# A change to a kernel

A Trainium2 kernel in raw Bass. Each change is traced through the code before it is run; then its result is given, and at the end why.

## The inputs

From the reference program:

~~~python
kernel_name = 'mk_metaformer_d1_conv_nhwc256_r4_212c16'
~~~

The reference program's inputs, by name, type and shape:

~~~text
x: float32 [8, 16, 16, 64]
L0_conv_w_in: float32 [64, 64]
L0_conv_b_in: float32 [64]
L0_conv_dw_kernel: float32 [3, 3, 1, 64]
L0_conv_dw_bias: float32 [64]
L0_conv_ln_gamma: float32 [64]
L0_conv_ln_beta: float32 [64]
L0_conv_w_off: float32 [64, 144]
L0_conv_b_off: float32 [144]
L0_conv_w_mask: float32 [64, 72]
L0_conv_b_mask: float32 [72]
L0_conv_w_out: float32 [64, 64]
L0_conv_b_out: float32 [64]
L0_ffn_Wr: float32 [64, 8]
L0_ffn_br: float32 [8]
L0_ffn_ln_g: float32 [8, 64]
L0_ffn_ln_b: float32 [8, 64]
L0_ffn_W1: float32 [8, 64, 256]
L0_ffn_b1: float32 [8, 256]
L0_ffn_W2: float32 [8, 256, 64]
L0_ffn_b2: float32 [8, 64]
~~~

## The kernel

This version passes the check below. Parts that the changes do not touch are left out, as marked.

~~~python
from contextlib import ExitStack
import concourse.bass as bass
from concourse import mybir
F32 = mybir.dt.float32
F16 = mybir.dt.float16
ALU = mybir.AluOpType
ACT = mybir.ActivationFunctionType
AX = mybir.AxisListType
P = 128
B, H, W, C = 8, 16, 16, 64
G, K2 = 8, 9
GC = C // G
Q = G // 2
S = G * K2
TILES = B * H * W // P
PAIRS = B // 2
TP = TILES // PAIRS
HW = H * W
CELLS, LOC = 4, 5
KC = H * CELLS
NV = GC * 2 * LOC
NP = Q * K2
TR = 4
NG = NP // TR
PB = 6
NBK = NP // PB
WC = 3
SC = S // WC
E, HID = 8, 256
HC = HID // P
HR = 4
DR = 3
W_SCALE = 2.0 ** 8
V_SCALE = 2.0 ** 6
Z_SCALE = 2.0 ** 8
W1_SCALE = 2.0 ** 6
X_SCALE = 2.0 ** 6
LINKS = 41
BR = 33
NR = 97
PE_AT = {"samples_t": 1, "project_out": 3, "router_t": 9, "router": 11, "experts_t": 12, "outputs_t": 28,
         "input_t": 4, "convolve": 6, "project_in": 7, "conv_t": 14, "offsets": 16,
         "expert_in": [18, 19, 20, 21, 22, 23, 24, 25] + [26, 27, 28, 29, 30, 31, 32, 33],
         "expert_out": [21, 21, 22, 23, 24, 25, 26, 27] + [30, 30, 31, 31, 32, 33, 34, 35],
         "bias_1": [2, 4, 6, 8]}
ACT_AT = {"samples_out": 2, "z_out": 10, "router_exp": 16, "zn_out": 13, "outputs_out": 27,
          "pad_image": 5, "block_diagonal": 8, "conv_gelu": 15, "tap_exp": 20, "hat_x_abs": 21, "hat_x": 21,
          "hidden": [20, 20, 21, 22, 23, 24, 25, 26] + [27, 28, 29, 30, 31, 32, 33, 34],
          "row_abs": [23, 25, 27, 30], "row_hat": [24, 26, 28, 31], "row_high": [24, 26, 29, 32],
          "w1_high": [9, 11, 13],
          "row_abs_0": [-1, -1, 4, 12], "row_hat_0": [-1, -1, 5, 13], "row_high_0": [-1, -1, 6, 14]}
DVE_AT = {"input_moments": 0, "input_norm": 2, "input_low": 4, "conv_moments": 5, "image_low": 7, "conv_norm": 8, "coordinates": 12,
          "cells": 13, "row_distance": [14, 15, 16, 17], "tap_weights": 18,
          "residual": 3, "inner_norm": 5, "zn_norm": 7, "zn_low": 9, "route": 9, "expert_weights": 11, "combine": 19,
          "row_distance_0": [-1, -1, -1, 3], "bias_1": [2, 3, 4, 6], "w1_scale": 6, "w1_low": 9}
POOL_AT = {"rstd0": 1, "rstd1": 5, "rstd2": 2, "rstd3": 3, "hat_low": [8, 9, 10, 11],
           "hat_low_0": [-1, 1, 3, 6]}
TAP_SUM_AT = [2, 3, 4, 5]
def first(i):
    return isinstance(i, int) and i == 0
def last(i):
    return isinstance(i, int) and i == PAIRS - 1
CI = {}
_at = 0
for _name, _n in (("ident", P), ("ubase", S), ("vbase", 2 * S), ("pix", H), ("loc", LOC), ("thr", CELLS - 1),
                  ("before", E * E), ("mhalf", 4)):
    CI[_name] = (_at, _at + _n)
    _at += _n
NCONST = _at
def build(nc, x, affine, taps, biases, vectors, W1, b1, W2, b2, table, out):
    x_d = x.rearrange("b h w c -> (b h w) c").rearrange("(t p) c -> p t c", p=P)
    out_d = out.rearrange("b h w c -> (b h w) c").rearrange("(t p) c -> p t c", p=P)
    with ExitStack() as ctx:
        def sb(name, shape, dtype=F32):
            return ctx.enter_context(nc.sbuf_tensor(name, shape, dtype))
        def bank(name):
            return ctx.enter_context(nc.psum_tensor(name, [P, 512], F32))
        def sem(name):
            return ctx.enter_context(nc.semaphore(name))
        const = sb("const", [P, NCONST])
        x_tok = sb("x_tok", [P, TILES, C])
        aff = sb("aff", [C + 1, 2 * C + 3 * S + E])
        w_in_s = aff[0:C, 0:C]
        w_out_s = aff[:, C:2 * C]
        w_om = aff[:, 2 * C:2 * C + 3 * S]
        w_r = aff[:, 2 * C + 3 * S:]
        dw_high = sb("dw_high", [P, K2, C], F16)
        dw_low = sb("dw_low", [C, K2, C], F16)
        w_in_high = sb("w_in_high", [P, C], F16)
        w_in_low = sb("w_in_low", [C, C], F16)
        bias_raw = sb("bias_raw", [1, 2, C])
        bias = sb("bias", [BR, 2, C], F16)
        ones = sb("ones", [BR, P], F16)
        inside = sb("inside", [BR, H, CELLS], F16)
        vec = sb("vec", [C, 2 + E + E * (C + 1)])
        gam = vec[:, 0:1]
        bet = vec[:, 1:2]
        lng_t = vec[:, 2:2 + E]
        lnb_col = vec[:, 2 + E:].rearrange("c (e m) -> c e m", e=E)
        w1_high = sb("w1_high", [P, E * HID], F16)
        w1_low = sb("w1_low", [NR, E * HID], F16)
        w2_s = sb("w2_s", [P, E * HC, C])
        b2_bc = sb("b2_bc", [P, E * C])
        ident = const[:, CI["ident"][0]:CI["ident"][1]]
        before = const[:, CI["before"][0]:CI["before"][1]]
        mhalf = const[:, CI["mhalf"][0]:CI["mhalf"][1]]
        pix = const[:, CI["pix"][0]:CI["pix"][1]].unsqueeze(1)
        loc = const[:, CI["loc"][0]:CI["loc"][1]].unsqueeze(1)
        thr = const[:, CI["thr"][0]:CI["thr"][1]].unsqueeze(1)
        ubase = const[:, CI["ubase"][0]:CI["ubase"][1]].rearrange("p (q k g) -> p q k g", q=Q, g=2)
        vbase = [const[:, CI["vbase"][0] + h * S:CI["vbase"][0] + (h + 1) * S]
                 .rearrange("p (q k g) -> p q k g", q=Q, g=2) for h in range(2)]
        ln_sum = [sb(f"ln_sum{n}", [P, TP]) for n in range(4)]
        ln_mean = [sb(f"ln_mean{n}", [P, TP]) for n in range(4)]
        ln_ss = [sb(f"ln_ss{n}", [P, TP]) for n in range(4)]
        ln_var = [sb(f"ln_var{n}", [P, TP]) for n in range(4)]
        ln_rstd = [sb(f"ln_rstd{n}", [P, TP]) for n in range(4)]
        ln_xc = [sb(f"ln_xc{n}", [P, TP, C]) for n in range(4)]
        ln_sq = sb("ln_sq", [P, TP, C])
        x_in = sb("x_in", [P, TP, C])
        xn = sb("xn", [P, TP, C])
        xpad = sb("xpad", [P, 3, 2, H + 2, W], F16)
        x1n = sb("x1n", [P, TP, C])
        x1_t = sb("x1_t", [C + 1, TP * P])
        v_hi = sb("v_hi", [P, B, Q, GC, 2, LOC], F16)
        v_lo = sb("v_lo", [P, B, Q, GC, 2, LOC], F16)
        u = sb("u", [P, TP, S])
        v = sb("v", [P, TP, S])
        mx = sb("mx", [P, TP, G])
        es = sb("es", [P, TP, S])
        ex = es
        esum = sb("esum", [P, TP * Q, 2])
        rsum = sb("rsum", [P, TP * Q, 2])
        mask = es[:].rearrange("p t s -> p (t s)")
        past = sb("past", [P, TP * S, CELLS + 1])
        cell = sb("cell", [P, TP * S])
        uloc = cell
        dl = sb("dl", [P, TP * S, LOC])
        dv = [sb(f"dv{r}", [P, S, H]) for r in range(DR)]
        onehot = sb("onehot", [P, 2, TP * S, CELLS])
        hat_y = sb("hat_y", [P, 2, TP * S, H])
        hat_part = hat_y[:].rearrange("p o s y -> p o (s y)").bitcast(F16).rearrange("p o (n h) -> p o n h", h=2)
        wx = sb("wx", [P, 2, TP * NP, 2 * LOC])
        wk = [sb(f"wk{r}", [P, SC, H, CELLS]) for r in range(2)]
        wk_t = [sb(f"wk_t{r}", [P, TR, P]) for r in range(3)]
        prod = [sb(f"prod{r}", [P, NP, GC, 2 * LOC]) for r in range(2)]
        dw_bc, dw_h, dw_l = (prod[0][:, :, :, :].rearrange("p n c l -> p (n c l)")[:, i * K2 * C:(i + 1) * K2 * C]
                             .rearrange("p (k c) -> p k c", c=C) for i in range(3))
        samp = sb("samp", [P, TP, G, GC])
        samp_t = sb("samp_t", [C + 1, TP * P])
        x2 = sb("x2", [P, TP, C])
        out_s = x_tok
        z = sb("z", [P, TP, C])
        zn = sb("zn", [P, TP, C])
        z_t = samp_t
        zn_both = sb("zn_both", [P, TP * P], F16)
        zn_high = sb("zn_high", [NR, TP * P], F16)
        lg = sb("lg", [P, TP, E])
        lmax = sb("lmax", [P, TP])
        le = sb("le", [P, TP, E])
        lx = sb("lx", [P, TP, E])
        cmp_gt = sb("cmp_gt", [P, TP, E, E])
        cmp_eq = sb("cmp_eq", [P, TP, E, E])
        rank = sb("rank", [P, TP, E])
        rank_eq = sb("rank_eq", [P, TP, E])
        top = sb("top", [P, TP, E])
        ptop = sb("ptop", [P, TP, E])
        psm = sb("psm", [P, TP])
        prs = sb("prs", [P, TP])
        wexp = sb("wexp", [P, TP, E])
        h_all = sb("h_all", [P, HR, HC, 2 * P])
        h_t = [h_all[:, r, :, :] for r in range(HR)]
        w1_raw = h_all[0:C, :, :, :].rearrange("p r a n -> p (r a n)")
        bias_1 = h_all[C:C + 1, :, :, :].rearrange("p r a n -> p (r a n)")
        y_sb = sb("y_sb", [P, E // 2, 2 * P])
        yb = sb("yb", [P, 2 * E, C])
        ysum = sb("ysum", [P, 2, C])
        tr_ps = [bank(f"tr_ps{r}") for r in range(2)]
        ga_ps = [bank(f"ga_ps{r}") for r in range(2)]
        m_ps = [bank(f"m_ps{r}") for r in range(4)]
        s_x = sem("s_x")
# ... lines 182 to 199 left out
        s_xhi = sem("s_xhi")
        s_xpad = sem("s_xpad")
        s_conv = sem("s_conv")
        s_vps = sem("s_vps")
        s_vblk = sem("s_vblk")
# ... lines 205 to 250 left out
        N_X, N_TAB, N_WA, N_WD = 16, 16, 16 * 4, 16 * 4
        block = ctx.enter_context(nc.Block())
        @block.sync
        def _(sp):
# ... lines 255 to 260 left out
            sp.dma_start(w1_raw, W1).then_inc(s_wd, 16)
            sp.dma_start(bias_1, b1).then_inc(s_wd, 16)
            sp.dma_start(w2_s[:].rearrange("p a c -> p (a c)"), W2).then_inc(s_wd, 16)
            sp.dma_start(b2_bc[:], b2.to_broadcast([P, E * C])).then_inc(s_wd, 16)
# ... lines 265 to 269 left out
        def _(pool):
# ... lines 271 to 288 left out
            def rstd(n, count):
                pool.wait_ge(s_var[n], count)
                pool.tensor_tensor(ln_rstd[n][:], ln_var[n][:], mhalf, ALU.pow).then_inc(s_rstd[n], 1)
            def hat_low(a, t):
                pool.wait_ge(s_haty, TP * a + t + 1)
                words = hat_part[:, bass.ds(a % 2, 1), t * (S * H):(t + 1) * (S * H), :]
                pool.tensor_tensor(words[:, :, :, 0].rearrange("p o n -> p (o n)"), dv[t % DR][:].rearrange("p s y -> p (s y)"),
                                   words[:, :, :, 1].rearrange("p o n -> p (o n)"), ALU.subtract).then_inc(s_hlo, 1)
            def body(j, has_a, has_d):
                for c in range(TP * WC):
# ... lines 299 to 304 left out
                    pool.tensor_tensor(wk[c % 2][:],
# ... lines 306 to 309 left out
                                       ALU.mult).then_inc(s_wk, 1)
                    if c == POOL_AT["rstd0"] and has_a:
                        rstd(0, j + 2)
                    if c == POOL_AT["rstd2"] and has_d:
                        rstd(2, j)
                    if c == POOL_AT["rstd1"] and has_a:
                        rstd(1, j + 2)
                    if c == POOL_AT["rstd3"] and has_d:
                        rstd(3, j)
                    for t in range(TP):
                        if first(j) and c == POOL_AT["hat_low_0"][t]:
                            hat_low(0, t)
                        if has_a and c == POOL_AT["hat_low"][t]:
                            hat_low(j + 1, t)
            rstd(1, 1)
            hat_low(0, 0)
            body(0, True, False)
            with pool.Fori(1, PAIRS - 1) as j:
# ... lines 328 to 332 left out
        def _(dve):
            chain = [0, 0]
            def link(ins):
                chain[1] += 1
                ins.then_inc(s_chain, 1)
                dve.wait_ge(s_chain, chain[0] + chain[1])
            def moments(n, src, eps, read=None):
                link(dve.tensor_reduce(ln_sum[n][:], src, axis=AX.X, op=ALU.add))
                link(dve.tensor_scalar(ln_mean[n][:], ln_sum[n][:], 1.0 / C, None, ALU.mult))
                ins = dve.tensor_tensor(ln_xc[n][:], src, ln_mean[n][:].unsqueeze(2).to_broadcast([P, TP, C]), ALU.subtract)
                if read is None:
                    link(ins)
                else:
                    ins.then_inc(read[0], 1)
                    dve.wait_ge(read[0], read[1])
                link(dve.tensor_tensor(ln_sq[:], ln_xc[n][:], ln_xc[n][:], ALU.mult))
                link(dve.tensor_reduce(ln_ss[n][:], ln_sq[:], axis=AX.X, op=ALU.add))
                dve.tensor_scalar(ln_var[n][:], ln_ss[n][:], 1.0 / C, eps, ALU.mult, ALU.add).then_inc(s_var[n], 1)
            def normalise(n, dst, count, done):
                dve.wait_ge(s_rstd[n], count)
                dve.tensor_tensor(dst, ln_xc[n][:], ln_rstd[n][:].unsqueeze(2).to_broadcast([P, TP, C]),
                                  ALU.mult).then_inc(done, 1)
            def input_moments(a):
                link(dve.tensor_copy(x_in[:], x_tok[:, bass.ds(a * TP, TP), :]))
                moments(0, x_in[:], 1e-6)
            def input_low(a):
                dve.wait_ge(s_xhi, a + 1)
                src = m_ps[0][0:C, :].rearrange("c (i y x) -> c i y x", i=2, y=H)
                for dx in range(3):
                    lo, hi = max(0, 1 - dx), min(W, W + 1 - dx)
                    ins = dve.tensor_tensor(xpad[C:P, dx, :, 1:H + 1, lo:hi], src[:, :, :, lo + dx - 1:hi + dx - 1],
                                            xpad[0:C, dx, :, 1:H + 1, lo:hi], ALU.subtract)
                ins.then_inc(s_xpad, 1)
            def conv_moments(a):
                dve.wait_ge(s_conv, a + 1)
                moments(1, m_ps[2][:, 0:TP * C].rearrange("p (t c) -> p t c", c=C), 1e-6 * X_SCALE ** 2, (s_conv_rd, a + 1))
            def om_tile(t):
                return m_ps[2 + t // 2][:, 256 * (t % 2):256 * (t % 2) + 3 * S]
            def image_low(a):
                dve.wait_ge(s_vblk, a + 1)
                for i in range(2):
                    for g in range(2):
                        src = m_ps[3 - 3 * i][g * KC:(g + 1) * KC, 0:LOC * C].rearrange("p (l q g c) -> p g q c l", l=LOC, q=Q, g=2)
                        lo, hi = (v[g * KC:(g + 1) * KC, bass.ds(2 * a + i, 1), :, :, g, :]
                                  .rearrange("p o q c l -> p (o q) c l") for v in (v_lo, v_hi))
                        ins = dve.tensor_tensor(lo, src[:, g, :, :, :], hi, ALU.subtract)
                ins.then_inc(s_vlo, 1)
# ... lines 380 to 409 left out
            def row_distance(a, t):
                if t >= DR or not first(a):
                    dve.wait_ge(s_hlo, TP * a + (t - DR if t >= DR else 0) + (1 if t >= DR else 0))
                dve.tensor_tensor(dv[t % DR][:], v[:, t, :].unsqueeze(2).to_broadcast([P, S, H]),
                                  pix.to_broadcast([P, S, H]), ALU.subtract).then_inc(s_dv, 1)
            def tap_weights(a):
                dve.wait_ge(s_ex, a + 1)
                exv = ex[:].rearrange("p t (q k g) -> p (t q) k g", q=Q, g=2)
                link(dve.tensor_reduce(esum[:], exv.rearrange("p q k g -> p q g k"), axis=AX.X, op=ALU.add))
                link(dve.reciprocal(rsum[:], esum[:]))
                link(dve.tensor_tensor(mask.rearrange("p (q k g) -> p q k g", k=K2, g=2), exv,
                                       rsum[:].unsqueeze(2).to_broadcast([P, TP * Q, K2, 2]), ALU.mult))
                dve.wait_ge(s_hx, a + 1)
                dve.tensor_tensor(wx[:, bass.ds(a % 2, 1), :, :].rearrange("p o n (g l) -> p (o n g) l", l=LOC),
                                  dl[:], mask.unsqueeze(2).to_broadcast([P, TP * S, LOC]),
                                  ALU.mult).then_inc(s_wx, 1)
            def weigh(j, t, n):
                dve.wait_ge(s_ga, j * (TP * NG) + t * NG + -(-(n + 1) * PB // TR))
                dve.tensor_tensor(
                    prod[t % 2][:, n * PB:(n + 1) * PB, :, :],
                    ga_ps[n % 2][:, 0:PB * NV].rearrange("p (n c l) -> p n c l", n=PB, c=GC),
                    wx[:, bass.ds(j % 2, 1), t * NP + n * PB:t * NP + (n + 1) * PB, :].rearrange("p o n l -> p (o n) l")
                    .unsqueeze(2).to_broadcast([P, PB, GC, 2 * LOC]), ALU.mult).then_inc(s_ga_rd, 1)
            def tap_sum(j, t, q):
                dve.wait_ge(s_ga_rd, j * (TP * NBK) + t * NBK + TAP_SUM_AT[q] + 1)
                if t == 0 and q == 0 and not first(j):
                    dve.wait_ge(s_sT, j)
                ins = dve.tensor_reduce(
                    samp[:, t, 2 * q:2 * q + 2, :],
                    prod[t % 2][:, q * K2:(q + 1) * K2, :, :].rearrange("p k c (g l) -> p g c k l", g=2),
                    axis=AX.XY, op=ALU.add)
                if t == TP - 1 and q == Q - 1:
                    ins.then_inc(s_samp, 1)
            def add_bias_1(q):
                n = slice(q * 512, (q + 1) * 512)
                dve.wait_ge(s_lnb_ps, q + 1)
                dve.tensor_tensor(bias_1[:, n], m_ps[1][C:C + 1, :], bias_1[:, n], ALU.add).then_inc(s_bias, 1)
            def scale_w1():
                dve.wait_ge(s_lnb_ps, HR)
                for e in range(E):
                    ins = dve.tensor_scalar(w1_raw[:, e * HID:(e + 1) * HID], w1_raw[:, e * HID:(e + 1) * HID],
                                            lng_t[:, e:e + 1], W1_SCALE, ALU.mult, ALU.mult)
                ins.then_inc(s_w1s, 1)
            def low_w1():
                dve.wait_ge(s_w1h, 3)
                dve.wait_ge(s_bias, HR)
                dve.tensor_tensor(w1_low[0:C, :], w1_raw, w1_high[0:C, :], ALU.subtract)
                dve.scalar_tensor_tensor(w1_low[NR - 1:NR, :], bias_1, W1_SCALE, w1_low[C:C + 1, :],
                                         ALU.mult, ALU.subtract).then_inc(s_w1, 1)
            def residual(d, weighed=None):
                dve.wait_ge(s_proj, d + 1)
                if last(d):
                    dve.wait_ge(s_out, 2 * d)
                else:
                    dve.wait_ge(s_ga_rd, weighed)
                dve.tensor_tensor(x2[:], m_ps[1][:, 0:TP * C].rearrange("p (t c) -> p t c", c=C),
                                  x_tok[:, bass.ds(d * TP, TP), :], ALU.add).then_inc(s_x2, 1)
                dve.wait_ge(s_x2, d + 1)
                moments(2, x2[:], 1e-5)
            def inner_norm(d):
                normalise(2, z[:], d + 1, s_z)
                dve.wait_ge(s_z, d + 1)
                moments(3, z[:], 1e-5)
            def zn_low(d):
                dve.wait_ge(s_znt, d + 1)
                dve.scalar_tensor_tensor(zn_both[C:P, :], m_ps[0][0:C, :], Z_SCALE, zn_both[0:C, :],
                                         ALU.mult, ALU.subtract).then_inc(s_znl, 1)
# ... lines 477 to 495 left out
            def expert_weights(d):
                dve.wait_ge(s_lx, d + 1)
                link(dve.tensor_tensor(ptop[:], lx[:], top[:], ALU.mult))
                link(dve.tensor_reduce(psm[:], ptop[:], axis=AX.X, op=ALU.add))
                link(dve.reciprocal(prs[:], psm[:]))
                link(dve.tensor_tensor(wexp[:], ptop[:], prs[:].unsqueeze(2).to_broadcast([P, TP, E]), ALU.mult))
            def combine(d, i):
                dve.wait_ge(s_yt, 2 * d + i + 1)
                for t in range(2):
                    ins = dve.tensor_tensor(yb[:, t * E:(t + 1) * E, :],
                                            m_ps[2 + t][:, :].rearrange("p (e c) -> p e c", c=C),
                                            b2_bc[:].rearrange("p (e c) -> p e c", c=C), ALU.add)
                ins.then_inc(s_y_rd, 1)
                dve.wait_ge(s_y_rd, 2 * d + i + 1)
                wv = wexp[:, 2 * i:2 * i + 2, :].rearrange("p t e -> p (t e)").unsqueeze(2)
                link(dve.tensor_tensor(yb[:], yb[:],
                                       wv.to_broadcast([P, 2 * E, C]), ALU.mult))
                link(dve.tensor_reduce(ysum[:], yb[:].rearrange("p (t e) c -> p t c e", e=E), axis=AX.X, op=ALU.add))
                dve.tensor_tensor(out_s[:, bass.ds(d * TP + 2 * i, 2), :], ysum[:], x2[:, 2 * i:2 * i + 2, :], ALU.add).then_inc(s_out, 1)
            def body(j, has_a, has_d):
                dve.wait_ge(s_wx, j + 1)
                for m in range(TP * NBK):
                    if has_a:
                        if m == DVE_AT["input_moments"]:
                            input_moments(j + 1)
                        if m == DVE_AT["input_norm"]:
                            normalise(0, xn[:], j + 2, s_xn)
                        if m == DVE_AT["input_low"]:
                            input_low(j + 1)
                        if m == DVE_AT["conv_moments"]:
                            conv_moments(j + 1)
                        if m == DVE_AT["image_low"]:
                            image_low(j + 1)
                        if m == DVE_AT["conv_norm"]:
                            normalise(1, x1n[:], j + 2, s_x1n)
                        if m == DVE_AT["coordinates"]:
                            coordinates(j + 1)
                        if m == DVE_AT["cells"]:
                            cells(j + 1)
                        for t in range(TP):
                            if m == DVE_AT["row_distance"][t]:
                                row_distance(j + 1, t)
                            if first(j) and m == DVE_AT["row_distance_0"][t]:
                                row_distance(0, t)
                        if m == DVE_AT["tap_weights"]:
                            tap_weights(j + 1)
                    if has_d:
                        if m == DVE_AT["residual"]:
                            residual(j - 1, j * (TP * NBK) + m)
                        if m == DVE_AT["inner_norm"]:
                            inner_norm(j - 1)
                        if m == DVE_AT["zn_norm"]:
                            normalise(3, zn[:], j, s_zn)
                        if m == DVE_AT["zn_low"]:
                            zn_low(j - 1)
                        if m == DVE_AT["route"]:
                            route(j - 1)
                        if m == DVE_AT["expert_weights"]:
                            expert_weights(j - 1)
                        if m == DVE_AT["combine"]:
                            combine(j - 1, 0)
                    if first(j):
                        for q in range(HR):
                            if m == DVE_AT["bias_1"][q]:
                                add_bias_1(q)
                        if m == DVE_AT["w1_scale"]:
                            scale_w1()
                        if m == DVE_AT["w1_low"]:
                            low_w1()
                    weigh(j, m // NBK, m % NBK)
                    for q in range(Q):
                        if m % NBK == TAP_SUM_AT[q]:
                            tap_sum(j, m // NBK, q)
                if has_d:
                    combine(j - 1, 1)
            dve.wait_ge(s_x, N_X)
            input_moments(0)
            dve.wait_ge(s_tab, N_TAB)
            dve.wait_ge(s_wa, N_WA)
            dve.tensor_scalar(dw_h, dw_bc, X_SCALE, None, ALU.mult)
            dve.tensor_scalar(w_in_s, w_in_s, V_SCALE, None, ALU.mult)
            dve.tensor_scalar(bias_raw[:, 0, :], bias_raw[:, 0, :], X_SCALE, None, ALU.mult)
            link(dve.tensor_scalar(bias_raw[:, 1, :], bias_raw[:, 1, :], V_SCALE, None, ALU.mult))
            for half in range(2):
                rows = slice(half * C, (half + 1) * C)
                dve.tensor_tensor(dw_high[rows, :, :], ident[rows, rows].unsqueeze(1).to_broadcast([C, K2, C]),
                                  dw_h[rows, :, :], ALU.mult)
                dve.tensor_copy(w_in_high[rows, :], w_in_s)
            dve.wait_ge(s_zero, 1)
            link(dve.tensor_copy(bias[0:1, :, :], bias_raw[:]))
            dve.tensor_tensor(dw_l[0:C, :, :], ident[0:C, 0:C].unsqueeze(1).to_broadcast([C, K2, C]),
                              dw_h[0:C, :, :], ALU.mult)
            dve.tensor_tensor(w_in_low[:], w_in_s, w_in_high[0:C, :], ALU.subtract)
            link(dve.tensor_tensor(bias[BR - 1:BR, :, :], bias_raw[:], bias[0:1, :, :], ALU.subtract))
            dve.tensor_tensor(dw_low[:], dw_l[0:C, :, :], dw_high[0:C, :, :], ALU.subtract).then_inc(s_dwd, 1)
            normalise(0, xn[:], 1, s_xn)
            input_low(0)
            conv_moments(0)
            dve.wait_ge(s_zero, 2)
            image_low(0)
            normalise(1, x1n[:], 1, s_x1n)
            coordinates(0)
            row_distance(0, 0)
            cells(0)
            row_distance(0, 1)
            tap_weights(0)
            row_distance(0, 2)
            body(0, True, False)
            before_loop, chain[1] = chain[1], 0
            with dve.Fori(1, PAIRS - 1) as j:
                chain[0] = (j - 1) * LINKS + before_loop
                body(j, True, True)
            assert chain[1] == LINKS, chain[1]
            chain[0], chain[1] = before_loop + (PAIRS - 2) * LINKS, 0
            body(PAIRS - 1, False, True)
            residual(PAIRS - 1)
            inner_norm(PAIRS - 1)
            normalise(3, zn[:], PAIRS, s_zn)
            zn_low(PAIRS - 1)
            route(PAIRS - 1)
            expert_weights(PAIRS - 1)
            combine(PAIRS - 1, 0)
            combine(PAIRS - 1, 1)
        @block.scalar
        def _(act):
            act.wait_ge(s_zero, 1)
            act.wait_ge(s_wa, N_WA)
            def pad_image(a):
                act.wait_ge(s_xnT, a + 1)
                if not first(a):
                    act.wait_ge(s_vps, a)
                src = m_ps[0][0:C, :].rearrange("c (i y x) -> c i y x", i=2, y=H)
                for dx in range(3):
                    lo, hi = max(0, 1 - dx), min(W, W + 1 - dx)
                    ins = act.copy(xpad[0:C, dx, :, 1:H + 1, lo:hi], src[:, :, :, lo + dx - 1:hi + dx - 1])
                ins.then_inc(s_xhi, 1)
            def block_diagonal(a):
                act.wait_ge(s_vps, a + 1)
                for i in range(2):
                    for g in range(2):
                        src = m_ps[3 - 3 * i][g * KC:(g + 1) * KC, 0:LOC * C].rearrange("p (l q g c) -> p g q c l", l=LOC, q=Q, g=2)
                        ins = act.copy(v_hi[g * KC:(g + 1) * KC, bass.ds(2 * a + i, 1), :, :, g, :]
                                       .rearrange("p o q c l -> p (o q) c l"), src[:, g, :, :, :])
                ins.then_inc(s_vblk, 1)
            def conv_gelu(a):
                act.wait_ge(s_x1nT, a + 1)
                act.activation(x1_t[0:C, :], m_ps[0][0:C, :], ACT.Gelu, bias=bet, scale=gam).then_inc(s_x1t, 1)
            def tap_exp(a):
                act.wait_ge(s_es, a + 1)
                act.activation(ex[:], es[:], ACT.Exp).then_inc(s_ex, 1)
            def hat_x_abs(a):
                act.wait_ge(s_dl, a + 1)
                act.activation(dl[:], dl[:], ACT.Abs).then_inc(s_absl, 1)
            def hat_x(a):
                act.wait_ge(s_absl, a + 1)
                act.activation(dl[:], dl[:], ACT.Relu, bias=1.0 / (W_SCALE * V_SCALE), scale=-1.0 / (W_SCALE * V_SCALE)).then_inc(s_hx, 1)
            def row_abs(a, t):
                act.wait_ge(s_dv, a * TP + t + 1)
                act.activation(dv[t % DR][:], dv[t % DR][:], ACT.Abs).then_inc(s_absv, 1)
            def row_hat(a, t):
                act.wait_ge(s_absv, a * TP + t + 1)
                act.activation(dv[t % DR][:], dv[t % DR][:], ACT.Relu, bias=W_SCALE, scale=-W_SCALE).then_inc(s_hat, 1)
            def row_high(a, t):
                act.wait_ge(s_hat, a * TP + t + 1)
                if t == 0 and not first(a):
                    act.wait_ge(s_wk, (a - 1) * (TP * WC))
                act.copy(hat_part[:, bass.ds(a % 2, 1), t * (S * H):(t + 1) * (S * H), 1].rearrange("p o n -> p (o n)"),
                         dv[t % DR][:].rearrange("p s y -> p (s y)")).then_inc(s_haty, 1)
            def samples_out(d):
                act.wait_ge(s_sT, d + 1)
                act.copy(samp_t[0:C, :], m_ps[1][0:C, :]).then_inc(s_st, 1)
            def z_out(d):
                act.wait_ge(s_zT, d + 1)
                act.copy(z_t[0:C, :], m_ps[1][0:C, :]).then_inc(s_zt, 1)
            def zn_out(d):
                act.wait_ge(s_znT, d + 1)
                act.activation(zn_high[0:C, :], m_ps[0][0:C, :], ACT.Copy, scale=Z_SCALE)
                act.activation(zn_both[0:C, :], m_ps[0][0:C, :], ACT.Copy, scale=Z_SCALE).then_inc(s_znt, 1)
            def router_exp(d):
                act.wait_ge(s_le, d + 1)
                act.activation(lx[:], le[:], ACT.Exp).then_inc(s_lx, 1)
            def hidden(d, n):
                act.wait_ge(s_h, d * (2 * E) + n + 1)
                if n >= HR or last(d):
                    act.wait_ge(s_y_mm, d * (2 * E) + n - HR + 1)
                act.activation(h_t[n % HR][:].rearrange("p a n -> p (a n)"), m_ps[n % 2][:, :], ACT.Gelu,
                               scale=1.0 / (W1_SCALE * Z_SCALE)).then_inc(s_ht, 1)
            def high_w1(n):
                if n < 2:
                    act.wait_ge(s_w1s, 1)
                    act.copy(w1_high[n * C:(n + 1) * C, :], w1_raw).then_inc(s_w1h, 1)
                else:
                    act.wait_ge(s_bias, HR)
                    act.activation(w1_low[C:C + 1, :], bias_1, ACT.Copy, scale=W1_SCALE).then_inc(s_w1h, 1)
            def outputs_out(d, i):
                act.wait_ge(s_y_mm, d * (2 * E) + (i + 1) * E)
                if i == 1 or last(d):
                    act.wait_ge(s_yt, 2 * d + i)
                for b in range(2):
                    ins = act.copy(y_sb[:, 2 * b:2 * b + 2, :].rearrange("p e n -> p (e n)"), m_ps[2 + b][:, :])
                ins.then_inc(s_ysb, 1)
            def body(j, has_a, has_d):
                for n in range(TP * NG):
                    act.wait_ge(s_tr, j * (TP * NG) + n + 1)
                    if n >= 3 or not first(j):
                        act.wait_ge(s_ga, j * (TP * NG) + n - 2)
                    act.copy(wk_t[n % 3][:], tr_ps[n % 2][:, :].rearrange("p (n m) -> p n m", n=TR)).then_inc(s_wkt, 1)
                    if has_d:
                        if n == ACT_AT["samples_out"]:
                            samples_out(j - 1)
                        if n == ACT_AT["z_out"]:
                            z_out(j - 1)
                        if n == ACT_AT["router_exp"]:
                            router_exp(j - 1)
                        if n == ACT_AT["zn_out"]:
                            zn_out(j - 1)
                    if has_a:
                        if n == ACT_AT["pad_image"]:
                            pad_image(j + 1)
                        if n == ACT_AT["block_diagonal"]:
                            block_diagonal(j + 1)
                        if n == ACT_AT["conv_gelu"]:
                            conv_gelu(j + 1)
                        if n == ACT_AT["tap_exp"]:
                            tap_exp(j + 1)
                        if n == ACT_AT["hat_x_abs"]:
                            hat_x_abs(j + 1)
                        if n == ACT_AT["hat_x"]:
                            hat_x(j + 1)
                        for t in range(TP):
                            if first(j) and n == ACT_AT["row_abs_0"][t]:
                                row_abs(0, t)
                            if first(j) and n == ACT_AT["row_hat_0"][t]:
                                row_hat(0, t)
                            if first(j) and n == ACT_AT["row_high_0"][t]:
                                row_high(0, t)
                            if n == ACT_AT["row_abs"][t]:
                                row_abs(j + 1, t)
                            if n == ACT_AT["row_hat"][t]:
                                row_hat(j + 1, t)
                            if n == ACT_AT["row_high"][t]:
                                row_high(j + 1, t)
                    if first(j):
                        for i in range(3):
                            if n == ACT_AT["w1_high"][i]:
                                high_w1(i)
                    if has_d:
                        for unit in range(2 * E):
                            if n == ACT_AT["hidden"][unit]:
                                hidden(j - 1, unit)
                        if n == ACT_AT["outputs_out"]:
                            outputs_out(j - 1, 0)
                if has_d:
                    outputs_out(j - 1, 1)
            pad_image(0)
            act.wait_ge(s_zero, 2)
            block_diagonal(0)
            conv_gelu(0)
            tap_exp(0)
            row_abs(0, 0)
            row_hat(0, 0)
            row_high(0, 0)
            hat_x_abs(0)
            hat_x(0)
            row_abs(0, 1)
            row_hat(0, 1)
            row_high(0, 1)
            body(0, True, False)
            with act.Fori(1, PAIRS - 1) as j:
                body(j, True, True)
            body(PAIRS - 1, False, True)
            samples_out(PAIRS - 1)
            z_out(PAIRS - 1)
            zn_out(PAIRS - 1)
            router_exp(PAIRS - 1)
            for n in range(2 * E):
                if n == E:
                    outputs_out(PAIRS - 1, 0)
                hidden(PAIRS - 1, n)
            outputs_out(PAIRS - 1, 1)
        @block.tensor
        def _(pe):
            pe.wait_ge(s_tab, N_TAB)
            pe.wait_ge(s_wa, N_WA)
            pe.wait_ge(s_dwd, 1)
            def transposes(src, dst):
                for t in range(TP):
                    if t == 0:
                        ins = pe.transpose(dst[:, 0:P], src[:, 0:2, :].rearrange("p t c -> p (t c)"), ident)
                    else:
                        ins = pe.transpose(dst[0:C, t * P:(t + 1) * P], src[:, t, :], ident)
                return ins
            def input_t(a):
                pe.wait_ge(s_xn, a + 1)
                transposes(xn, m_ps[0]).then_inc(s_xnT, 1)
            def convolve(a):
                pe.wait_ge(s_xpad, a + 1)
                for t in range(TP):
                    y0 = (t % 2) * (H // 2)
                    acc = m_ps[2][:, t * C:(t + 1) * C]
                    for k in range(K2):
                        dy, dx = k // 3, k % 3
                        px = xpad[:, dx, t // 2, y0 + dy:y0 + dy + H // 2, :].rearrange("c y x -> c (y x)")
                        pe.matmul(acc, px, dw_high[:, k, :], start=(k == 0), stop=False)
                        pe.matmul(acc, px[0:C, :], dw_low[:, k, :], start=False, stop=False)
                    ins = pe.matmul(acc, ones[:], bias[:, 0, :], start=False, stop=True)
                ins.then_inc(s_conv, 1)
            def project_in(a):
                for i in range(2):
                    for l in range(LOC):
                        px = xpad[:, min(l, 1), i, 1:H + 1, :].rearrange("c y x -> c (y x)")[:, max(l - 1, 0)::CELLS]
                        there = (ones[:, 0:KC] if l else inside[:].rearrange("r y x -> r (y x)"))
                        for g in range(2):
                            acc = m_ps[3 - 3 * i][g * KC:(g + 1) * KC, l * C:(l + 1) * C]
                            pe.matmul(acc, px, w_in_high[:], start=True, stop=False)
                            pe.matmul(acc, px[0:C, :], w_in_low[:], start=False, stop=False)
                            ins = pe.matmul(acc, there, bias[:, 1, :], start=False, stop=True)
                ins.then_inc(s_vps, 1)
            def conv_t(a, d=None):
                if d is not None:
                    pe.wait_ge(s_znl, d + 1)
                pe.wait_ge(s_x1n, a + 1)
                pe.wait_ge(s_vlo, a + 1)
                transposes(x1n, m_ps[0]).then_inc(s_x1nT, 1)
            def offsets(a):
                pe.wait_ge(s_x1t, a + 1)
                for t in range(TP):
                    ins = pe.matmul(m_ps[2 + t // 2][:, 256 * (t % 2):256 * (t % 2) + 3 * S],
                                    x1_t[:, t * P:(t + 1) * P], w_om, start=True, stop=True)
                ins.then_inc(s_om, 1)
            def transpose_weights(j, n):
                e = n % NG
                per = NG // WC
                c = (n // NG) * WC + e // per
                if e % per == 0:
                    pe.wait_ge(s_wk, j * (TP * WC) + c + 1)
                if n >= 2 or not first(j):
                    pe.wait_ge(s_wkt, j * (TP * NG) + n - 1)
                src = wk[c % 2][:].rearrange("p (n g) y x -> p n (g y x)", g=2)
                for i in range(TR):
                    ins = pe.transpose(tr_ps[n % 2][:, i * P:(i + 1) * P], src[:, (e % per) * TR + i, :], ident)
                ins.then_inc(s_tr, 1)
            def gather(j, n):
                pe.wait_ge(s_wkt, j * (TP * NG) + n + 1)
                t, e = n // NG, n % NG
                for i in range(TR):
                    p = e * TR + i
                    bk = t * NBK + p // PB
                    if p % PB == 0 and (bk >= 2 or not first(j)):
                        pe.wait_ge(s_ga_rd, j * (TP * NBK) + bk - 1)
                    v_h, v_l = (v[:, bass.ds(2 * j + t // 2, 1), p // K2, :, :, :].rearrange("p b c g l -> p (b c g l)")
                                for v in (v_hi, v_lo))
                    w_l, w_h = (wk_t[n % 3][:, i, :].bitcast(F16)[:, h::2] for h in range(2))
                    for w, v, st, sp in ((w_h, v_h, True, False), (w_h, v_l, False, False), (w_l, v_h, False, True)):
                        ins = pe.matmul(ga_ps[bk % 2][:, (p % PB) * NV:(p % PB + 1) * NV], w, v, start=st, stop=sp)
                ins.then_inc(s_ga, 1)
            def samples_t(d):
                pe.wait_ge(s_samp, d + 1)
                transposes(samp[:].rearrange("p t g c -> p t (g c)"), m_ps[1]).then_inc(s_sT, 1)
            def project_out(d):
                pe.wait_ge(s_st, d + 1)
                for t in range(TP):
                    ins = pe.matmul(m_ps[1][:, t * C:(t + 1) * C], samp_t[:, t * P:(t + 1) * P], w_out_s,
                                    start=True, stop=True)
                ins.then_inc(s_proj, 1)
            def router_t(d):
                pe.wait_ge(s_z, d + 1)
                transposes(z, m_ps[1]).then_inc(s_zT, 1)
            def router(d):
                pe.wait_ge(s_zt, d + 1)
                for t in range(TP):
                    ins = pe.matmul(m_ps[1][:, t * E:(t + 1) * E], z_t[:, t * P:(t + 1) * P], w_r, start=True, stop=True)
                ins.then_inc(s_lg, 1)
            def experts_t(d, images):
                pe.wait_ge(s_vlo, images)
                pe.wait_ge(s_zn, d + 1)
                transposes(zn, m_ps[0]).then_inc(s_znT, 1)
            def bias_product(q):
                if q == 0:
                    pe.wait_ge(s_wd, N_WD)
                else:
                    pe.wait_ge(s_bias, q)
                for i in range(2):
                    e = 2 * q + i
                    ins = pe.matmul(m_ps[1][0:C + 1, i * HID:(i + 1) * HID], lnb_col[:, e, :],
                                    w1_raw[:, e * HID:(e + 1) * HID], start=True, stop=True)
                ins.then_inc(s_lnb_ps, 1)
            def expert_in(d, n):
                if n == 0:
                    pe.wait_ge(s_znl, d + 1)
                if n == 1:
                    pe.wait_ge(s_lg_rd, d + 1)
                if n >= 2:
                    pe.wait_ge(s_ht, d * (2 * E) + n - 1)
                i, e = n // E, n % E
                for a in range(HC):
                    c0 = e * HID + a * P
                    pe.matmul(m_ps[n % 2][:, a * 2 * P:(a + 1) * 2 * P], w1_high[:, c0:c0 + P],
                              zn_both[:, i * 2 * P:(i + 1) * 2 * P], start=True, stop=False)
                    ins = pe.matmul(m_ps[n % 2][:, a * 2 * P:(a + 1) * 2 * P], w1_low[:, c0:c0 + P],
                                    zn_high[:, i * 2 * P:(i + 1) * 2 * P], start=False, stop=True)
                ins.then_inc(s_h, 1)
            def expert_out(d, n, last_es):
                i, e = n // E, n % E
                pe.wait_ge(s_ht, d * (2 * E) + n + 1)
                if n == 0:
                    pe.wait_ge(s_es, last_es)
                if n == E:
                    pe.wait_ge(s_y_rd, 2 * d + 1)
                rows, c0 = (e % 2) * C, (e // 2 % 2) * 2 * P
                for a in range(HC):
                    ins = pe.matmul(m_ps[2 + e // 4][rows:rows + C, c0:c0 + 2 * P], w2_s[:, e * HC + a, :],
                                    h_t[n % HR][:, a, :], start=(a == 0), stop=(a == HC - 1))
                ins.then_inc(s_y_mm, 1)
            def outputs_t(d, i):
                pe.wait_ge(s_ysb, 2 * d + i + 1)
                for t in range(2):
                    for e in range(E // 2):
                        ins = pe.transpose(m_ps[2 + t][:, e * P:(e + 1) * P], y_sb[:, e, t * P:(t + 1) * P], ident)
                ins.then_inc(s_yt, 1)
            def body(j, has_a, has_d):
                for n in range(TP * NG):
                    transpose_weights(j, n)
                    if n > 0:
                        gather(j, n - 1)
                    elif not first(j):
                        gather(j - 1, TP * NG - 1)
                    if has_d:
                        if n == PE_AT["samples_t"]:
                            samples_t(j - 1)
                        if n == PE_AT["project_out"]:
                            project_out(j - 1)
                        if n == PE_AT["router_t"]:
                            router_t(j - 1)
                        if n == PE_AT["router"]:
                            router(j - 1)
                        if n == PE_AT["experts_t"]:
                            experts_t(j - 1, j + 2 if has_a else PAIRS)
                    if first(j):
                        for q in range(HR):
                            if n == PE_AT["bias_1"][q]:
                                bias_product(q)
                    if has_a:
                        if n == PE_AT["input_t"]:
                            input_t(j + 1)
                        if n == PE_AT["convolve"]:
                            convolve(j + 1)
                        if n == PE_AT["project_in"]:
                            project_in(j + 1)
                        if n == PE_AT["conv_t"]:
                            conv_t(j + 1, j - 1 if has_d else None)
                        if n == PE_AT["offsets"]:
                            offsets(j + 1)
                    if has_d:
                        for unit in range(2 * E):
                            if n == PE_AT["expert_in"][unit]:
                                expert_in(j - 1, unit)
                            if n == PE_AT["expert_out"][unit]:
                                expert_out(j - 1, unit, j + 2 if has_a else PAIRS)
                        if n == PE_AT["outputs_t"]:
                            outputs_t(j - 1, 0)
                if has_d:
                    outputs_t(j - 1, 1)
            input_t(0)
            convolve(0)
            project_in(0)
            conv_t(0)
            pe.wait_ge(s_zero, 2)
            offsets(0)
            body(0, True, False)
            pe.wait_ge(s_w1, 1)
# ... lines 967 to 969 left out
            gather(PAIRS - 1, TP * NG - 1)
            samples_t(PAIRS - 1)
            project_out(PAIRS - 1)
            router_t(PAIRS - 1)
            router(PAIRS - 1)
            experts_t(PAIRS - 1, PAIRS)
            for i in range(2):
                for n in range(E + 2):
                    if n < E:
                        expert_in(PAIRS - 1, i * E + n)
                    if n >= 2:
                        expert_out(PAIRS - 1, i * E + n - 2, PAIRS)
                outputs_t(PAIRS - 1, i)
def layout(inputs):
    import numpy as np
# ... lines 985 to 1020 left out
def kernel(**inputs):
# ... lines 1022 to 1027 left out
    for name, a in layout(inputs).items():
        a = _np.ascontiguousarray(a)
        arrays[f"in_{name}"] = a
        args.append(nc.dram_tensor(f"in_{name}", a.shape, _mybir.dt.from_np(a.dtype), kind="ExternalInput").ap())
    args.append(nc.dram_tensor("out_dram", (B, H, W, C), F32, kind="ExternalOutput").ap())
# ... lines 1033 to 1036 left out
~~~

## The check

Each version is built for the chip and then run in the instruction-level simulator with its race detector on. The run must end, and the outputs must be finite and agree with the reference within bounds. A version can fail by a data race, a semaphore race, a deadlock, NaN or inf, wrong values, a read of memory that it has not written, or a refusal by the build. The simulator fills memory that was never written with NaN and refuses most reads of bytes that still belong to an earlier tile. The race detector takes semaphore waits and drains, with what follows from them, as order. Queue order serves between TensorE's matmuls and transposes, except in the row-tile case below; on another engine it does not order a compute instruction's write after an earlier compute instruction's read, whatever the distance. It also counts as data races, when nothing orders them, two engines on one PSUM bank and 32-partition quadrant, reads included; two matmuls from different row tiles of one tiling mode into one bank and quadrant; and two Pool instructions in which different Q7 cores both read or both write the same 16 partitions, the cores being counted from each operand's start partition. A wait on an engine's compute instruction covers its earlier compute instructions. Most reads of SBUF or PSUM bytes last written under another tensor's name are refused, padding included.

## Change 1, to the kernel above

~~~diff
--- before.py
+++ after.py
@@ -38,11 +38,11 @@
 LINKS = 41
 BR = 33
 NR = 97
-PE_AT = {"samples_t": 1, "project_out": 3, "router_t": 9, "router": 11, "experts_t": 12, "outputs_t": 28,
-         "input_t": 4, "convolve": 6, "project_in": 7, "conv_t": 14, "offsets": 16,
+PE_AT = {"samples_t": 1, "project_out": 4, "router_t": 9, "router": 11, "experts_t": 12, "outputs_t": 28,
+         "input_t": 4, "convolve": 8, "project_in": 7, "conv_t": 14, "offsets": 16,
          "expert_in": [18, 19, 20, 21, 22, 23, 24, 25] + [26, 27, 28, 29, 30, 31, 32, 33],
          "expert_out": [21, 21, 22, 23, 24, 25, 26, 27] + [30, 30, 31, 31, 32, 33, 34, 35],
-         "bias_1": [2, 4, 6, 8]}
+         "bias_1": [3, 5, 7, 9]}
 ACT_AT = {"samples_out": 2, "z_out": 10, "router_exp": 16, "zn_out": 13, "outputs_out": 27,
           "pad_image": 5, "block_diagonal": 8, "conv_gelu": 15, "tap_exp": 20, "hat_x_abs": 21, "hat_x": 21,
           "hidden": [20, 20, 21, 22, 23, 24, 25, 26] + [27, 28, 29, 30, 31, 32, 33, 34],
@@ -53,7 +53,7 @@
           "cells": 13, "row_distance": [14, 15, 16, 17], "tap_weights": 18,
           "residual": 3, "inner_norm": 5, "zn_norm": 7, "zn_low": 9, "route": 9, "expert_weights": 11, "combine": 19,
           "row_distance_0": [-1, -1, -1, 3], "bias_1": [2, 3, 4, 6], "w1_scale": 6, "w1_low": 9}
-POOL_AT = {"rstd0": 1, "rstd1": 5, "rstd2": 2, "rstd3": 3, "hat_low": [8, 9, 10, 11],
+POOL_AT = {"rstd0": 1, "rstd1": 5, "rstd2": 2, "rstd3": 4, "hat_low": [8, 9, 10, 11],
            "hat_low_0": [-1, 1, 3, 6]}
 TAP_SUM_AT = [2, 3, 4, 5]
 def first(i):
@@ -624,6 +624,7 @@
                 act.wait_ge(s_xnT, a + 1)
                 if not first(a):
                     act.wait_ge(s_vps, a)
+                    act.wait_ge(s_conv, a)
                 src = m_ps[0][0:C, :].rearrange("c (i y x) -> c i y x", i=2, y=H)
                 for dx in range(3):
                     lo, hi = max(0, 1 - dx), min(W, W + 1 - dx)
@@ -801,6 +802,7 @@
                     ins = pe.matmul(acc, ones[:], bias[:, 0, :], start=False, stop=True)
                 ins.then_inc(s_conv, 1)
             def project_in(a):
+                pe.wait_ge(s_xpad, a + 1)
                 for i in range(2):
                     for l in range(LOC):
                         px = xpad[:, min(l, 1), i, 1:H + 1, :].rearrange("c y x -> c (y x)")[:, max(l - 1, 0)::CELLS]
~~~

### Trace

1. The hunks in order.
 - `PE_AT`: `project_out` 3→4 (`m_ps[1]`, `s_proj`), `convolve` 6→8 (`m_ps[2]`, reads `xpad`, `s_conv`), `bias_1` 2,4,6,8→3,5,7,9 (`m_ps[1]`, `s_lnb_ps`).
 - `POOL_AT`: `rstd3` 3→4 (`ln_rstd[3]`).
 - `pad_image`: added wait `s_conv >= a`.
 - `project_in`: added wait `s_xpad >= a + 1`.

2. Does `project_out` at 4 starve anyone? The trip counts are TP=4, NG=9, NBK=6: PE runs n=0..35 and DVE m=0..23. Its consumer `residual` sits at m=3, after `weigh` 2, which needs `s_ga` = ceil(18/4) = 5. That is gather 4, issued at PE n=5, so project_out is already issued. Its own wait `s_st` comes from ACT n=2. Between n=1 and n=9 nothing else on PE writes `m_ps[1]` in a `has_d` body. `samp_t` is overwritten by `z_out` only after `s_zT`, from a later matmul. Nothing breaks here.

3. Swapped order: `project_in` at 7 now precedes `convolve` at 8. project_in with i=1 writes `m_ps[0]`, which `pad_image` (ACT) and `input_low` (DVE) read. Formerly convolve's `s_xpad` wait stood ahead of it. The new `pe.wait_ge(s_xpad, a + 1)` restores that: `s_xpad` follows input_low, which waited on `s_xhi` from pad_image. Both readers and both xpad halves are covered.
 For `m_ps[3]` (i=0) and `m_ps[2]`, the last reader of the previous trip is `combine(j-1, 1)` at the end of the DVE body. input_low stands later on the DVE queue, and a wait on an engine's compute instruction covers its earlier compute instructions.

4. xpad write after read. pad_image(a) writes `xpad[0:C]`, read by project_in(a-1) and convolve(a-1). `s_vps >= a` alone would no longer cover convolve, since it comes second. `act.wait_ge(s_conv, a)` covers it: a=1 needs 1, given by convolve(0); a=2 needs 2, given in body 0; a=3 needs 3, given in body 1. input_low's half follows through `s_xhi`. Only PE increments `s_conv`, monotonically, so the extra waiter makes no semaphore race. The prologue keeps convolve(0) before project_in(0), and `s_xpad >= 1` is met by input_low(0).

5. Can convolve at 8 deadlock with conv_moments at m=5? DVE must first finish weigh 4, needing `s_ga` = ceil(30/4) = 8, i.e. gather 7. That is issued at n=8 before convolve. gather 7 contains p=30, bk=5, and waits `s_ga_rd >= 4`: weighs 0..3, done. project_in at n=7 needs input_low at m=4, after weigh 3 (`s_ga` 6, gather 5 at n=6). pad_image at ACT n=5 needs input_t at n=4 and transposes up to n=5. No cycle arises. ACT n=8 needs `s_tr` for n=8 and `s_vps` from n=7, both available.

6. The same PE point against `has_d` work: `router_t` at n=9 waits `s_z` from inner_norm at m=5, which follows conv_moments at m=5. convolve at 8 stands before router_t, so this chain moves. Offsets at 16 overwrite `m_ps[2]` only after `s_x1t`, downstream of conv_norm and so of the conv_moments read.

7. `bias_1` in body 0. q=0 at n=3: add_bias_1(0) at m=2 follows weigh 1 (`s_ga` 3, gather 2, n=3, before the product). q=1 at n=5: m=3 follows weigh 2 (gather 4, n=5). q=2 at n=7 waits `s_bias >= 2` from m=3 and stands before project_in; m=4 runs input_low before its add. q=3 at n=9 waits `s_bias >= 3`; m=6 follows weigh 5 (`s_ga` 9, gather 8, n=9). ACT stops at n=9 in high_w1(0) until scale_w1 at m=6, but PE n=9 needs only copies 0..8. It runs through, and `m_ps[1]` has no other user in that body.

8. `rstd3` at c=4. Its source `s_var[3]` comes from m=5, its user zn_norm is at m=7. wk chunk 4 now precedes it; the pool's chunk waits are partly left out. Buffer `wk[0]` was last used by chunk 2, transposed at n=6..8, none of which needs rstd3. rstd2 at c=2 precedes, and rstd1 at c=5 comes later, needed only at m=8. experts_t at n=12 waits on m=7, reachable. `ln_rstd[3]` is rewritten only after a newer `s_var[3]`, later on DVE than the old read.

9. Last trip: body(3, False, True) has no convolve or project_in; project_out at 4 and rstd3 at 4 keep the orders above. LINKS is untouched, no `link` call changed.

10. The riskiest new access is pad_image's write of xpad after the later convolve, closed by `act.wait_ge(s_conv, a)`; next is project_in's write of `m_ps[0]`, closed by its `s_xpad` wait. No fault was found; the forecast is a pass.

Verdict before the run: it passes the check (chance of passing: 95 in 100).

### Result

The version passed the check.

## Why change 1 passed

A near version failed with a data race:

~~~text
RaceCondition: Single-core race (core 0)
WRITE(xpad) without proper synchronization with prior op READ(xpad) which is PE instruction #278, but this WRITE is only synchronized with PE instructions through #256.
Prior Instruction I-2834 :  PE Matmult out=[dt.float32@m_ps3_set+32768:[[512, 64], [1, 64]]] in=[dt.float16@w_in_high_set:[[64, 128], [1, 64]], dt.float16@xpad_set+16:[[1728, 128], [4, 64]]] start_tensor_calc=True stop_tensor_calc=False tile_size=(128, 64) tile_position=(0, 64) 
[cut]
~~~

From that version to this one:

~~~diff
--- before.py
+++ after.py
@@ -625,4 +625,5 @@
                 if not first(a):
                     act.wait_ge(s_vps, a)
+                    act.wait_ge(s_conv, a)
                 src = m_ps[0][0:C, :].rearrange("c (i y x) -> c i y x", i=2, y=H)
                 for dx in range(3):
@@ -802,4 +803,5 @@
                 ins.then_inc(s_conv, 1)
             def project_in(a):
+                pe.wait_ge(s_xpad, a + 1)
                 for i in range(2):
                     for l in range(LOC):
~~~

Moving `convolve` to 8 puts `project_in` at 7 ahead of it. The kernel before the change had `convolve`'s `pe.wait_ge(s_xpad, a + 1)` earlier on the PE queue, so `project_in`'s reads of `xpad` were ordered after both writers. The new `pe.wait_ge(s_xpad, a + 1)` in `project_in` restores that order.

The near version lacks it. The message does not name the writer, but a count very likely does. PE issues 148 instructions before body 0, and 108 more through n=6 (100 transposes and gathers, two bias products of 2, `input_t` 4), which makes #256, the end of gather 5. At n=7 come 4 transposes, 12 gather matmuls, 2 bias matmuls and 3 for the first `acc`, so #278 is `project_in(1)`, i=0, l=0, g=1, into `m_ps3`.

A write known to follow PE only through #256 fits `input_low(1)` at m=4, after `weigh` 3 with `s_ga` at 6. That write fills `xpad[C:P]`, which #278 reads.

The rule comes from the check: it takes semaphore waits and drains, with what follows from them, as order. The near version also lacked `act.wait_ge(s_conv, a)`. In the printed order that wait is redundant: `pad_image(a)` waits on `s_xnT`, raised by `input_t(a)`, which PE issues after `convolve(a-1)`, and a wait on an engine's compute instruction covers its earlier compute instructions.

On a chip. No chip run of this version is shown, and a pass in the simulator leaves that open.

The trace in hindsight. The forecast was right. Step 3 decided it: "The new `pe.wait_ge(s_xpad, a + 1)` restores that" names the wait whose absence the near run reports.

Step 10 is wrong to call `pad_image`'s write of `xpad` the riskiest access: `act.wait_ge(s_xnT, a + 1)` already closes that write without `act.wait_ge(s_conv, a)`, since `input_t(2)` in body 1 follows `convolve(1)` in body 0 on PE. The riskier access was `project_in`'s read of `xpad`, which step 10 mentions only as a write of `m_ps[0]`.

The counts in steps 2, 5 and 7 hold: `s_ga` 5 for `weigh` 2, 8 for `weigh` 4, 9 for `weigh` 5. Step 8 leaned on Pool waits that are left out; the pass settles its deadlock doubt in the simulator.

To carry over. When two consumers of one buffer swap places on a queue, check whether the one now first relied on a wait inside the other, and whether a wait added elsewhere is already implied by an earlier one.
